# A change to a kernel

A Trainium2 kernel in Tile. Each change is traced through the code before it is run; then its result is given, and at the end why.

## The inputs

From the reference program:

~~~python
kernel_name = 'mk_decoder_preln_d2_seqx_r4_3b2358'
~~~

The reference program's inputs, by name, type and shape:

~~~text
x: float32 [16, 112, 512]
ctx_2048: float32 [16, 375, 512]
mask_BxSx4224_bf0: bool [16, 112, 1056]
L0_attn_weight_qkv: float32 [768, 512]
L0_attn_weight_proj: float32 [512, 512]
L0_xattn_ln_w: float32 [512]
L0_xattn_ln_b: float32 [512]
L0_xattn_wq: float32 [2048, 512]
L0_xattn_wq_scale: float32 []
L0_xattn_q_in_scale: float32 [512]
L0_xattn_wqx: float32 [2048, 512]
L0_xattn_wqx_scale: float32 []
L0_xattn_qx_in_scale: float32 [512]
L0_xattn_wk: float32 [1024, 512]
L0_xattn_wk_scale: float32 []
L0_xattn_k_in_scale: float32 [512]
L0_xattn_wv: float32 [1024, 512]
L0_xattn_wv_scale: float32 []
L0_xattn_v_in_scale: float32 [512]
L0_xattn_w_kv_x: float32 [2048, 512]
L0_xattn_qln_w: float32 [128]
L0_xattn_qln_b: float32 [128]
L0_xattn_kln_w: float32 [128]
L0_xattn_kln_b: float32 [128]
L0_xattn_qxln_w: float32 [128]
L0_xattn_qxln_b: float32 [128]
L0_xattn_kxln_w: float32 [128]
L0_xattn_kxln_b: float32 [128]
L0_xattn_wproj: float32 [512, 4096]
L0_xattn_proj_w_scale: float32 []
L0_xattn_proj_in_scale: float32 []
L0_xattn_proj_smooth: float32 [4096]
L0_ffn_gate_w: float32 [512, 8]
L0_ffn_w1: float32 [8, 512, 448]
L0_ffn_w2: float32 [8, 448, 512]
L0_ffn_w3: float32 [8, 512, 448]
L0_ffn_sw1: float32 [512, 448]
L0_ffn_sw2: float32 [448, 512]
L0_ffn_sw3: float32 [512, 448]
L0_ffn_expert_bias: float32 [8]
L1_attn_Wq: float32 [512, 512]
L1_attn_bq: float32 [512]
L1_attn_Wk: float32 [512, 512]
L1_attn_bk: float32 [512]
L1_attn_Wv: float32 [512, 512]
L1_attn_bv: float32 [512]
L1_attn_Wo: float32 [512, 512]
L1_attn_bo: float32 [512]
L1_xattn_wq: float32 [512, 512]
L1_xattn_wk: float32 [512, 512]
L1_xattn_wv: float32 [512, 512]
L1_xattn_wo: float32 [512, 512]
L1_ffn_W_up: float32 [2048, 512]
L1_ffn_W_gate: float32 [2048, 512]
L1_ffn_W_down: float32 [512, 2048]
~~~

## The kernel

This version passes the check below. Parts that the changes do not touch are left out, as marked.

~~~python
import math
from contextlib import ExitStack, contextmanager
import concourse.bass as bass
import concourse.tile as tile
from concourse import mybir
from concourse._compat import with_exitstack
from concourse.masks import make_identity
F32 = mybir.dt.float32
F32R = mybir.dt.float32r
BF16 = mybir.dt.bfloat16
U16 = mybir.dt.uint16
I32 = mybir.dt.int32
# ... lines 13 to 17 left out
P = 128
B, S, D = 16, 112, 512
SC = 375
CC = 125
NCH = 3
KC = D // P
# ... lines 24 to 26 left out
E, HID = 8, 448
HC = 112
MOE_WIDTHS = (KC * HID, KC * HID, 4 * D)
MT = (2 * B * S + E * (P - 1)) // P
# ... lines 31 to 33 left out
EPS = 1e-5
# ... lines 35 to 42 left out
class Ctx:
    @contextmanager
    def stage(self, name, **banks):
        pool = lambda n, **kw: self.tc.tile_pool(name=n, bufs=1, reuse_waits="tile", **kw)
        with pool(f"ps_{name}", space=PSUM) as self.psum, pool(name) as wk:
            self.banks = banks
            yield wk
def chunks(slot, at, c, n, rows=P):
    return slot[:rows, at : at + c * n].rearrange("p (c n) -> p c n", c=c)
def new_piece(k, what, dt=F32):
    return k.wpool.tile([P, PIECE], dt, tag="w", name=f"w_{what}", bufs=PIECES)
def load_piece(k, what, src):
    piece = new_piece(k, what)
    k.nc.sync.dma_start(out=piece[:, : src.shape[-1]], in_=src)
    return piece
def load_pieces(k, what, src, widths):
    pieces, at = [], 0
# ... lines 60 to 63 left out
def row_stats(k, rows, t):
    nc, n = k.nc, len(rows)
    st = k.small.tile([t, n, 6], F32, tag="bn_st", name="bn_st")
    mv = k.small.tile([t, n, 2], F32, tag="bn_mv", name="bn_mv")
    rs = k.small.tile([t, n], F32, tag="bn_rs", name="bn_rs")
# ... lines 69 to 73 left out
def normalize(k, dst, src, mv, rs, i):
    k.nc.vector.tensor_scalar(
        dst, src, mv[:, i, 0:1], rs[:, i : i + 1], ALU.subtract, ALU.mult
    )
def transposed(k, src, t):
    ps = k.psum.tile([P, KC, t], F32, tag="tr", name="ps_xt", bufs=k.banks["tr"])
    for c in range(KC):
        k.nc.tensor.transpose(ps[:, c, :], src[:, c * P : (c + 1) * P], k.ident[:t, :t])
    return ps
def block_xt(k, wk, rows, t):
    nc = k.nc
    xt = wk.tile([P, KC, len(rows) * t], F32, tag="xt", name="xt", bufs=1)
    mv, rs = row_stats(k, rows, t)
    for i, r in enumerate(rows):
        xn = wk.tile([t, D], F32, tag="xn", name="xn", bufs=2)
# ... lines 89 to 91 left out
class NarrowQuad:
    def __init__(self, k, wk, t, q, keys, v, dst, scale):
        self.k, self.wk, self.t, self.q, self.keys, self.v = k, wk, t, q, keys, v
        self.dst, self.scale = dst, scale
    def scores(self):
        k, nc, t, wk = self.k, self.k.nc, self.t, self.wk
        ps = k.psum.tile([t, 4, 512], F32, tag="quad", name="ps_s", bufs=1)
# ... lines 99 to 115 left out
        self.pr = []
        for r in range(4):
            sums = k.small.tile([t, 4], F32, tag="nq_s", name="nq_s")
            pr = wk.tile([t, 4, t], F32, tag="pr", name="pr", bufs=6)
            for j in range(4):
                nc.scalar.activation(
                    pr[:, j, :], ps[:, j, r * t : (r + 1) * t], AF.Exp, bias=mx[:, j, r : r + 1],
                    scale=self.scale, accum_out=sums[:, j : j + 1],
# ... lines 124 to 127 left out
    def transpose_probs(self, r):
        k, nc, t = self.k, self.k.nc, self.t
        ps = k.psum.tile([t, 4, t], F32, tag="tr", name="ps_pt", bufs=1)
        for j in range(4):
            nc.tensor.transpose(ps[:, j, :], self.pr[r][:, j, :], k.ident[:t, :t])
        self.pt = self.wk.tile([t, 4, t], F32, tag="ptt", name="ptt", bufs=2)
        nc.scalar.copy(self.pt, ps)
    def values(self, r):
        k, nc, t = self.k, self.k.nc, self.t
        if r == 0:
            self.av = k.psum.tile([P, 4, t], F32, tag="acc", name="ps_av", bufs=1)
        for j in range(4):
            nc.tensor.matmul(
                self.av[32 * j : 32 * j + 32, r, :], self.v(r, j), self.pt[:, j, :],
                start=True, stop=True,
            )
        if r == 3:
            nc.vector.tensor_copy(self.dst, self.av)
def narrow_attention(k, blocks):
    for step in blocks[0].before():
        step()
    todo, after = [], []
    for i, block in enumerate(blocks):
        todo += blocks[i + 1].before() if i + 1 < len(blocks) else []
        for group in range(block.groups):
            share = -(-len(todo) // (block.groups - group))
            quad = block.quad(group)
            quad.scores()
            for r in range(4):
                for _ in range(share // 4 + (r < share % 4)):
                    if todo:
                        todo.pop(0)()
                if r == 0 and after:
                    after.pop(0)()
                quad.transpose_probs(r)
                quad.values(r)
            after.append(lambda block=block, group=group: block.after(group))
    after.pop(0)()
# ... lines 166 to 176 left out
def out_rows(k, at, w, i, t, nk=KC):
    po = k.psum.tile([t, D], F32, tag="mm", name="ps_o", bufs=k.banks["mm"])
# ... lines 179 to 183 left out
class Attn0Block:
    def __init__(self, k, wk, first, groups):
        self.k, self.wk, self.first, self.groups = k, wk, first, groups
        self.rows = chunks(new_piece(k, "rows"), 0, GB, D)
        for i in range(groups):
            n = first + i
            k.nc.scalar.dma_start(
                out=self.rows[:, i, :], in_=k.a["x_sb"][n * P : (n + 1) * P, :]
            )
        self.rows = [self.rows[:, i, :] for i in range(groups)]
        self.at = {}
    def before(self):
        k, wk, nc, n = self.k, self.wk, self.k.nc, self.groups * P
        w0, w1, _ = k.weights["attn0"]
# ... lines 198 to 204 left out
        def wide(dst, w):
            ps = k.psum.tile([P, 512], F32, tag="mm", name="ps_q", bufs=2)
            for c in range(KC):
                nc.tensor.matmul(ps[:, :n], w[:, c], self.xt[:, c, :n], start=c == 0, stop=c == 3)
            nc.vector.tensor_copy(dst, ps[:, :n])
        def queries(g):
            wide(self.qt[:, g, :n], wq[:, :, g * P : (g + 1) * P])
        def values(i):
            pv = k.psum.tile([P, P], F32, tag="mm", name="ps_v", bufs=2)
            for c in range(KC):
                nc.tensor.matmul(
                    pv, self.xt[:, c, i * P : (i + 1) * P], wv[:, c, :], start=c == 0, stop=c == 3
                )
            nc.scalar.copy(self.vn[:, i, :], pv)
        return (
            [start, lambda: wide(self.kt[:, :n], wkk)]
            + [lambda g=g: queries(g) for g in range(4)]
            + [lambda i=i: values(i) for i in range(self.groups)]
            + ([lambda: first_weights(k, wk)] if self.first == GB else [])
        )
    def quad(self, i):
        self.at[i] = self.wk.tile([P, KC, P], F32, tag="at", name="at", bufs=2)
        tok = slice(i * P, (i + 1) * P)
# ... lines 228 to 231 left out
    def after(self, i):
        k, n = self.k, self.first + i
        po = out_rows(k, self.at[i], chunks(k.weights["attn0"][2], 0, KC, 512), 0, P)
        k.nc.vector.tensor_tensor(self.rows[i], self.rows[i], po, ALU.add)
        k.nc.sync.dma_start(out=k.x_dram[n * P : (n + 1) * P, :], in_=self.rows[i])
        last = n == B * S // P - 1
        for m in ([n - 1] if n else []) + ([n] if last else []):
            k.nc.sync.dma_start(
                out=k.x[m * P // B : (m + 1) * P // B],
# ... lines 241 to 247 stand in the diff
        mask = causal_mask(k, wk, P)
        m3 = mask.rearrange("p (a b) -> p a b", b=16)
        nc.gpsimd.affine_select(
            out=m3, in_=m3, pattern=[[16, 8], [0, 16]], compare_op=ALU.is_ge, fill=NEG,
            base=15, channel_multiplier=-1,
        )
        mask_to_bf(k, wk, mask)
        narrow_attention(
            k, [Attn0Block(k, wk, i, min(GB, total - i)) for i in range(0, total, GB)]
        )
def scaled_shift(k, dst, src, at):
    k.nc.scalar.activation(
        dst, src, AF.Identity, bias=k.vec[:, at + 1 : at + 2], scale=k.vec[:, at : at + 1]
    )
def rsqrt(k, dst, src, scale, bias):
    nc, n = k.nc, src.free_size()
    nc.gpsimd.tensor_scalar(dst, src, scale, bias, ALU.mult, ALU.add)
    nc.gpsimd.tensor_tensor(
        dst, dst, bc(k.minus_half[: dst.shape[0]], [dst.shape[0], n]), ALU.pow
    )
def round_fp8(k, wk, y, dst):
    nc = k.nc
    n = y.shape[1]
    m = wk.tile([P, n, S], BF16, tag="r8_m", name="r8_m", bufs=2)
    t = wk.tile([P, n, S], BF16, tag="r8_t", name="r8_t", bufs=2)
    nc.vector.tensor_scalar(y, y, FP8_MAX, -FP8_MAX, ALU.min, ALU.max)
    nc.vector.tensor_scalar(m.bitcast(U16), y.bitcast(U16), 0x7F80, None, ALU.bitwise_and)
    nc.vector.tensor_scalar(m, m, 2.0**-6, 1.5 * 2.0**4, ALU.max, ALU.mult)
    nc.vector.tensor_tensor(t, y, m, ALU.add)
    nc.gpsimd.tensor_tensor(dst, t, m, ALU.subtract)
class Weights:
    PARTS = {
        "self": (
            (0, 0, 512, 0, True), (1, 0, 256, 4, True), (1, 1024, 256, 8, False),
            (2, 0, 512, None, False),
        ),
        "cross": ((0, 0, 512, 12, True), (1, 0, 512, None, False)),
    }
    def __init__(self, k, what, q, wk):
        self.parts, self.raw = self.PARTS[what], 2 if what == "cross" and q else 3
        src = k.a[f"{what}_w"][q].rearrange("p (m n) -> p m n", n=PIECE)
        if what == "cross":
# ... lines 290 to 302 stand in the diff
        n = heads.shape[1]
        mean = k.small.tile([P, 16], F32, tag="w_mean", name="w_mean")[:, :n]
# ... lines 305 to 327 stand in the diff
def two_parts(k, out, lhs, w, first=True, last=True):
    n = w[0].shape[1]
    for c in range(n):
        for i in range(2):
            k.nc.tensor.matmul(
# ... lines 333 to 365 stand in the diff
    k.nc.sync.dma_start(out=y, in_=k.yx_dram[b])
    xq = wk.tile([P, KC, S], F32, tag="xqx", name="xqx", bufs=2)
# ... lines 368 to 383 stand in the diff
        nc.scalar.activation(sq[:, :4], pq, AF.Square)
        nc.vector.tensor_reduce(var[:, :4], sq[:, :4], AX.X, ALU.add)
        nc.scalar.activation(sq[:, 4:], pkv[:, :2, :], AF.Square)
        nc.vector.tensor_reduce(var[:, 4:], sq[:, 4:], AX.X, ALU.add)
        rsqrt(k, var, var, 1.0 / P, EPS)
        for at, n, ps in ((0, 4, pq), (4, 2, pkv[:, :2, :])):
            nc.vector.tensor_tensor(
                self.qk[:, at : at + n], ps, bc(var[:, at : at + n].unsqueeze(2), [S, n, P]),
                ALU.mult,
            )
        nc.scalar.copy(self.v, pkv[:, 2:, :])
    def transpose(self):
        k, wk, nc = self.k, self.wk, self.k.nc
# ... lines 397 to 410 stand in the diff
            )
        mx = k.small.tile([S, 4], F32, tag="su_m", name="su_m")
        sums = k.small.tile([S, 4], F32, tag="su_s", name="su_s")
        self.pr = wk.tile([S, 4, S], F32, tag="pr", name="pr", bufs=3)
        nc.vector.tensor_reduce(mx, ps, AX.X, ALU.max)
        nc.vector.tensor_scalar(mx, mx, -scale, None, ALU.mult)
        for h in range(4):
            nc.scalar.activation(
                self.pr[:, h, :], ps[:, h, :], AF.Exp, bias=mx[:, h : h + 1], scale=scale,
                accum_out=sums[:, h : h + 1],
            )
        nc.vector.reciprocal(sums, sums)
# ... lines 423 to 436 stand in the diff
                start=True, stop=True,
            )
        self.o = smooth_fp8(k, wk, av, 4 * self.q)
    def output(self):
        add_output(self.k, self.b, self.o, self.w.get(3))
def smooth_fp8(k, wk, av, h0):
    y = wk.tile([P, 4, S], BF16, tag="r8_y", name="r8_y", bufs=3)
    k.nc.vector.tensor_tensor(
        y, av, bc(k.r_smooth[:, h0 : h0 + 4].unsqueeze(2), [P, 4, S]), ALU.mult
    )
    o = wk.tile([P, 4, S], F32R, tag="r8_o", name="r8_o", bufs=2)
# ... lines 448 to 454 stand in the diff
    order, then = [], 0
    for b in range(B):
        order.append((0, b))
        while then < (b - 2) * 11 // 13:
            order.append((1, then))
            then += 1
    order += [(1, b) for b in range(then, B)]
# ... lines 462 to 500 stand in the diff
    mx = k.small.tile([t, 1], F32, tag="ex_m", name="ex_m", bufs=4)
    nc.vector.tensor_reduce(mx, src, AX.X, ALU.max)
    nc.vector.tensor_scalar(mx, mx, -scale, None, ALU.mult)
    nc.scalar.activation(dst, src, AF.Exp, bias=mx, scale=scale, accum_out=sums)
class CrossUnit:
    def __init__(self, k, wk, q, b, w):
        self.k, self.wk, self.q, self.b, self.w = k, wk, q, b, w
        self.xq = wk.tile([P, KC, S], F32R, tag="xq", name="xq", bufs=2)
        k.nc.sync.dma_start(out=self.xq.bitcast(F32), in_=k.xx_dram[b])
        self.ct = wk.tile([P, KC, SC], F32, tag="ct", name="ct", bufs=2)
        k.nc.sync.dma_start(out=self.ct, in_=k.a["ctx_t"][b])
    def normed(self, dst, src):
        k, nc = self.k, self.k.nc
        t, n = src.shape[:2]
        sq = self.wk.tile([P, 4, P], F32, tag="sq", name="sq", bufs=2)[:t, :n]
        var = k.small.tile([P, n], F32, tag=f"cu_v{n}", name="cu_v")[:t]
        nc.scalar.activation(sq, src, AF.Square)
        nc.vector.tensor_reduce(var, sq, AX.X, ALU.add)
        rsqrt(k, var, var, 1.0 / P, EPS)
        nc.vector.tensor_tensor(dst, src, bc(var.unsqueeze(2), [t, n, P]), ALU.mult)
    def queries(self):
        k, wk = self.k, self.wk
        pq = k.psum.tile([S, 4, P], F32, tag="mm", name="ps_q", bufs=3)
        two_parts(k, pq, lambda c: self.xq[:, c, :], self.w.get(0))
        self.qn = wk.tile([S, 4, P], F32, tag="qn", name="qn", bufs=1)
        self.normed(self.qn, pq)
    def keys_values(self, ch):
        k, wk, nc = self.k, self.wk, self.k.nc
        w = chunks(self.w.kv, 0, KC, 512)
        if ch == 0:
            self.kn = wk.tile([CC, NCH, 2, P], F32, tag="kn", name="kn", bufs=1)
            self.vn = wk.tile([CC, NCH, 2, P], F32, tag="vn", name="vn", bufs=2)
        pkv = k.psum.tile([CC, 4, P], F32, tag="mm", name="ps_kv", bufs=3)
        for c in range(KC):
            nc.tensor.matmul(
                pkv, self.ct[:, c, ch * CC : (ch + 1) * CC], w[:, c, :], start=c == 0, stop=c == 3
            )
        self.normed(self.kn[:, ch], pkv[:, 0:2, :])
        nc.scalar.copy(self.vn[:, ch], pkv[:, 2:4, :])
    def transpose(self):
        k, wk, nc = self.k, self.wk, self.k.nc
        self.qt = wk.tile([P, 4, S], F32, tag="qt", name="qt", bufs=2)
        ps = k.psum.tile([P, 4, S], F32, tag="tr", name="ps_t", bufs=2)
        for h in range(4):
            nc.tensor.transpose(ps[:, h, :], self.qn[:, h, :], k.ident[:S, :S])
        scaled_shift(k, self.qt, ps, V_QXLN)
        self.kt = wk.tile([P, 2, SC], F32, tag="kt", name="kt", bufs=2)
        for g in range(2):
            ps = k.psum.tile([P, NCH, CC], F32, tag="tr", name="ps_t", bufs=2)
            for ch in range(NCH):
                nc.tensor.transpose(ps[:, ch, :], self.kn[:, ch, g, :], k.ident[:CC, :CC])
            scaled_shift(k, self.kt[:, g, :], ps.rearrange("p a b -> p (a b)"), V_KXLN)
    def scores(self, heads):
        k, wk, nc = self.k, self.wk, self.k.nc
        if heads[0] == 0:
            self.pr = wk.tile([S, 4, SC], F32, tag="pr", name="pr", bufs=2)
        sums = k.small.tile([S, 2], F32, tag="cx_s", name="cx_s")
        for i, h in enumerate(heads):
            ps = k.psum.tile([S, SC], F32, tag="sc", name="ps_s", bufs=2)
            nc.tensor.matmul(ps, self.qt[:, h, :], self.kt[:, h // 2, :], start=True, stop=True)
            exp_rows(k, self.pr[:, h, :], ps, 1.0 / math.sqrt(P), sums[:, i : i + 1])
        nc.vector.reciprocal(sums, sums)
        for i, h in enumerate(heads):
            pr = self.pr[:, h, :]
            nc.vector.tensor_scalar(pr, pr, sums[:, i : i + 1], None, ALU.mult)
    def transpose_probs(self):
        k, wk, nc = self.k, self.wk, self.k.nc
        self.pt = wk.tile([CC, NCH, 4, S], F32, tag="pt", name="pt", bufs=2)
        for ch in range(NCH):
            ps = k.psum.tile([CC, 4, S], F32, tag="tr", name="ps_pt", bufs=2)
            for h in range(4):
                nc.tensor.transpose(
                    ps[:, h, :], self.pr[:, h, ch * CC : (ch + 1) * CC], k.ident[:S, :S]
                )
            nc.scalar.copy(self.pt[:, ch], ps)
    def values(self):
        k, wk, nc = self.k, self.wk, self.k.nc
        av = k.psum.tile([P, 4, S], F32, tag="sc", name="ps_av", bufs=2)
        for g in range(2):
            for ch in range(NCH):
                nc.tensor.matmul(
                    av[:, 2 * g : 2 * g + 2, :], self.vn[:, ch, g, :],
                    self.pt[:, ch, 2 * g : 2 * g + 2, :], start=ch == 0, stop=ch == NCH - 1,
                )
        self.o = smooth_fp8(k, wk, av, 16 + 4 * self.q)
    def output(self):
        add_output(self.k, self.b, self.o, self.w.get(1))
def stage_fp8_cross(k):
    with k.stage("s2b", mm=3, tr=2, sc=2, acc=1) as wk:
        units = []
        for n in range(4 * B + 2):
            q, b = divmod(n, B)
            new = last = None
            if q < 4:
                if b == 0:
                    w = k.next_w
                new = CrossUnit(k, wk, q, b, w)
                units.append(new)
                new.queries()
                new.keys_values(0)
            if 0 < n <= 4 * B:
                last = units[n - 1]
                last.scores((0, 1))
            if new:
                new.keys_values(1)
            if last:
                last.scores((2, 3))
            if new:
                new.keys_values(2)
            if last:
                last.transpose_probs()
            if n > 1:
                units[n - 2].output()
            if last:
                last.values()
# ... lines 616 to 622 stand in the diff
    nc = k.nc
    gw = wk.tile([P, KC, E], F32, tag="gw", name="gw")
    nc.sync.dma_start(out=gw, in_=k.a["L0_ffn_gate_w"].rearrange("(c p) e -> p c e", p=P))
    bias = wk.tile([S, E], F32, tag="gbias", name="gbias")
    nc.sync.dma_start(out=bias, in_=k.a["gate_bias"].partition_broadcast(S))
    sh = [S, B, E]
    new = lambda n: wk.tile(sh, F32, tag=n, name=n)
    one = lambda n: wk.tile([S, B], F32, tag=n, name=n)
    io, s, bs, c = (new(f"g_{n}") for n in ("io", "s", "bs", "c"))
    m, d = one("g_m"), one("g_d")
# ... lines 633 to 636 left out
    ps = k.psum.tile(sh, F32, tag="acc", name="ps_g", bufs=1)
# ... lines 638 to 645 left out
    nc.vector.tensor_tensor(s, ps, wide(m), ALU.subtract)
# ... lines 647 to 649 left out
    nc.vector.tensor_tensor(s, s, wide(d), ALU.mult)
    nc.vector.tensor_tensor(bs, s, bc(bias.unsqueeze(1), sh), ALU.add)
    hot, gate = [], []
    for i in range(2):
        nc.vector.tensor_reduce(m, bs, AX.X, ALU.max)
        nc.vector.tensor_tensor(c, bs, wide(m), ALU.is_equal)
        nc.vector.scalar_tensor_tensor(c, c, -64.0, io, ALU.mult, ALU.add)
        nc.vector.tensor_reduce(d, c, AX.X, ALU.min)
        eq, g = new(f"g_eq{i}"), one(f"g_g{i}")
        nc.vector.tensor_tensor(eq, c, wide(d), ALU.is_equal)
        if i == 0:
            nc.vector.scalar_tensor_tensor(bs, eq, NEG, bs, ALU.mult, ALU.add)
        nc.vector.tensor_tensor(c, s, eq, ALU.mult)
        nc.vector.tensor_reduce(g, c, AX.X, ALU.add)
        hot.append(eq)
        gate.append(g)
    return hot, gate
def prefix(k, wk, x, n, tag):
    step, i = 1, 0
    while step < n:
        y = wk.tile(list(x.shape), F32, tag=f"{tag}{i % 2}", name=tag)
        k.nc.vector.tensor_copy(y[:, :step], x[:, :step])
        k.nc.vector.tensor_tensor(y[:, step:], x[:, step:], x[:, : n - step], ALU.add)
        x, step, i = y, 2 * step, i + 1
    return x
def routes(k, wk, hot, gate):
    nc = k.nc
    sh = [S, B, E]
    new = lambda n, shape, dt=F32: wk.tile(shape, dt, tag=n, name=n)
    sel = new("g_c", sh)
    nc.vector.tensor_tensor(sel, hot[0], hot[1], ALU.add)
    lower, ones = new("lower", [S, S]), new("ones", [S, S])
# ... lines 682 to 686 left out
    within = k.psum.tile(sh, F32, tag="acc", name="ps_w", bufs=1)
    nc.tensor.matmul(within, lower, sel, start=True, stop=True)
    rank = new("g_s", sh)
    nc.vector.tensor_copy(rank, within)
    per_b = k.psum.tile(sh, F32, tag="acc", name="ps_b", bufs=1)
    nc.tensor.matmul(per_b, ones, sel, start=True, stop=True)
    tot = new("g_tot", sh)
# ... lines 694 to 696 left out
    steps = new("g_st", [S, B])
# ... lines 698 to 700 left out
    over = new("g_over", [S, E, B])
# ... lines 702 to 705 left out
    nt = new("g_nt", [S, E])
    nc.vector.tensor_reduce(nt, over, AX.X, ALU.add)
    end = prefix(k, wk, nt, E, "g_end")
    first = new("g_first", [S, E])
    nc.vector.tensor_tensor(first, end, nt, ALU.subtract)
    tiles = new("g_ti", [S, MT])
    nc.gpsimd.iota(
        tiles, pattern=[[1, MT]], base=0, channel_multiplier=0, allow_small_or_imprecise_dtypes=True
    )
    past = new("g_past", [1, MT, E])
# ... lines 716 to 718 left out
    exp_f, exp_i = new("g_ef", [1, MT]), new("g_ei", [1, MT], I32)
# ... lines 720 to 729 left out
    tab = k.psum.tile([P, 2, MT], F32, tag="acc", name="ps_tab", bufs=1)
    slots = []
    for i in range(2):
# ... lines 733 to 742 left out
        slot = new(f"g_slot{i}", [S, B], I32)
        nc.vector.scalar_tensor_tensor(slot, t, float(P), pos, ALU.mult, ALU.add)
        slots.append(slot)
        what = new(f"g_what", [S, B, 2, MT])
        at = what[:, :, 0, :]
# ... lines 748 to 778 left out
def shared_expert(k, wk, xt, g):
# ... lines 780 to 783 left out
    for f in range(4):
        cols = slice(f * HC, (f + 1) * HC)
        p1 = k.psum.tile([HC, NT], F32, tag="sc", name="ps_1", bufs=2)
        p3 = k.psum.tile([HC, NT], F32, tag="mm", name="ps_3", bufs=3)
# ... lines 788 to 797 left out
        po = k.psum.tile([S, D], F32, tag="mm", name="ps_o", bufs=3)
# ... lines 799 to 810 left out
    p1 = k.psum.tile([P, HID], F32, tag="sc", name="ps_1", bufs=2)
    p3 = k.psum.tile([P, HID], F32, tag="mm", name="ps_3", bufs=3)
# ... lines 813 to 818 left out
    nc.scalar.activation(sl, p1, AF.Silu, scale=gate)
# ... lines 820 to 824 left out
    ps = k.psum.tile([HC, 4, P], F32, tag="tr", name="ps_ht", bufs=2)
# ... lines 826 to 829 left out
    po = k.psum.tile([P, D], F32, tag="mm", name="ps_y", bufs=3)
# ... lines 831 to 835 left out
def stage_moe(k):
    nc = k.nc
    with k.stage("s3", mm=3, tr=2, sc=2, acc=1) as wk:
        xt = wk.tile([P, KC, B * S], F32, tag="xts", name="xts")
        for g in range(NB):
            rows = [k.x[:, g * GB + i, :] for i in range(GB)]
            mv, rs = row_stats(k, rows, S)
            for i in range(GB):
                b = g * GB + i
                xn = wk.tile([P, D], F32, tag="row", name="xn", bufs=5)[:S]
# ... lines 846 to 849 left out
        idx, weight, slots, expert = routes(k, wk, hot, gate)
        for g in range(NB // 2):
            shared_expert(k, wk, xt, g)
        for j in range(MT):
            e = nc.sync.value_load(expert[:, j : j + 1], min_val=0, max_val=E - 1)
            src = k.a["moe_w"][bass.ds(e, 1)].rearrange("o p n -> (o p) n")
# ... lines 856 to 863 left out
        for what in ("attn1", "cross1"):
# ... lines 865 to 870 left out
class Attn1Block:
    def __init__(self, k, wk, g, rows):
        self.k, self.wk, self.g, self.groups, self.bias = k, wk, g, GB, rows
        self.at = {}
    def before(self):
        k, wk, nc = self.k, self.wk, self.k.nc
# ... lines 877 to 886 left out
            ps = k.psum.tile([P, NT], F32, tag="mm", name="ps_q", bufs=2)
# ... lines 888 to 895 left out
        def values(i):
            self.vn[i] = wk.tile([S, D], F32, tag="vn", name="vn", bufs=7)
            pv = out_rows(k, self.xt, wv, i, S)
            nc.vector.tensor_tensor(self.vn[i], pv, self.bias[:, 0, :], ALU.add)
# ... lines 900 to 906 left out
        self.at[i] = self.wk.tile([P, KC, S], F32, tag="at", name="at", bufs=2)
# ... lines 908 to 924 left out
def stage_cross1(k):
    nc = k.nc
    wq, wkk, wv, wo = (chunks(w, 0, KC, D) for w in k.weights["cross1"])
    scale = 1.0 / math.sqrt(D)
    with k.stage("s5", mm=3, tr=2, sc=2, acc=1) as wk:
        k.ternary.scales(wk)
        todo = [(q, m) for q in (0, 1) for m in range(3)]
        for g in range(NB):
# ... lines 933 to 937 left out
                    pp = k.psum.tile([P, NT], F32, tag="mm", name="ps_p", bufs=3)
# ... lines 939 to 944 left out
            for i in range(GB):
# ... lines 946 to 957 left out
                ps = k.psum.tile([S, SC + S], F32, tag="sc", name="ps_s", bufs=2)
# ... lines 959 to 966 left out
                pr = wk.tile([S, SC + S], F32, tag="pr", name="pr", bufs=2)
# ... lines 968 to 971 left out
                pt = k.psum.tile([CC, 4, S], F32, tag="tr", name="ps_pt", bufs=2)
# ... lines 973 to 980 left out
                av = k.psum.tile([P, KC, S], F32, tag="acc", name="ps_av", bufs=1)
                for f in range(KC):
                    cols = slice(f * P, (f + 1) * P)
# ... lines 984 to 990 left out
                at = wk.tile([P, KC, S], F32, tag="at", name="at", bufs=2)
# ... lines 992 to 994 left out
class Ternary:
    def __init__(self, k, pool):
        self.k, self.w = k, {}
        self.sums = pool.tile([P, 3, FQ], F32, tag="t_sums", name="t_sums")
        self.s = pool.tile([P, 3], F32, tag="t_s", name="t_s")
        self.half = pool.tile([P, 2, 3], F32, tag="t_half", name="t_half")
    def part(self, q, m):
        return self.k.a["ffn_w"][q][:, PIECE * m : PIECE * (m + 1)]
# ... lines 1003 to 1012 left out
        pt = self.k.psum.tile([P, 3], F32, tag="acc", name="ps_tot", bufs=1)
# ... lines 1014 to 1029 left out
def stage_ffn(k):
    nc, t = k.nc, k.ternary
    with k.stage("s6", mm=3, tr=2, sc=2, acc=1) as wk:
        todo = [(q, m) for q in (2, 3) for m in range(3)]
        for g in range(NB):
            rows = [k.x[:, g * GB + i, :] for i in range(GB)]
            xt = wk.tile([P, 2, KC, NT], F32R, tag="xt", name="xt", bufs=2)
            mv, rs = row_stats(k, rows, S)
            for i, r in enumerate(rows):
                xn = wk.tile([S, D], F32, tag="xn", name="xn", bufs=2)
                normalize(k, xn, r, mv, rs, i)
                ps = k.psum.tile([P, KC, S], F32, tag="sc", name="ps_xt", bufs=2)
                for c in range(KC):
                    nc.tensor.transpose(ps[:, c, :], xn[:, c * P : (c + 1) * P], k.ident[:S, :S])
                tok = slice(i * S, (i + 1) * S)
                halves(k, xt[:, 0, :, tok], xt[:, 1, :, tok], ps)
            out = [
                k.psum.tile([S, D], F32, tag="mm" if i < 3 else "acc", name="ps_o", bufs=3 if i < 3 else 1)
                for i in range(GB)
            ]
            def down(n, h):
                q, f = divmod(n, 4)
                wd = chunks(t.w[q, 2], 0, 4, D)
                for i in range(GB):
                    for part in range(2):
                        nc.tensor.matmul(
                            out[i], h[:, part, i * S : (i + 1) * S], wd[:, f, :],
                            start=n == 0 and part == 0, stop=n == 4 * FQ - 1 and part == 1,
                        )
            for n in range(4 * FQ):
                q, f = divmod(n, 4)
                if todo and f == 0:
                    for m in range(3):
                        w = wk.tile([P, 2048], F32, tag="tern", name="tern", bufs=2)
                        t.load(wk, *todo.pop(0), w)
                cols = slice(f * P, (f + 1) * P)
                pu = k.psum.tile([P, NT], F32, tag="sc", name="ps_u", bufs=2)
                pg = k.psum.tile([P, NT], F32, tag="tr", name="ps_g", bufs=2)
                for m, pp in enumerate((pu, pg)):
                    w = chunks(t.w[q, m], 0, KC, 512)
                    for c in range(KC):
                        for part in range(2):
                            nc.tensor.matmul(
                                pp, w[:, c, cols], xt[:, part, c, :],
                                start=c == 0 and part == 0, stop=c == 3 and part == 1,
                            )
                sl = wk.tile([P, NT], F32, tag="sl", name="sl", bufs=2)
                nc.scalar.activation(sl, pu, AF.Silu, scale=t.s[:, 0:1])
                hf = wk.tile([P, NT], F32, tag="hf", name="hf", bufs=2)
                nc.vector.scalar_tensor_tensor(hf, pg, t.s[:, 1:2], sl, ALU.mult, ALU.mult)
# ... lines 1080 to 1085 left out
            for i in range(GB):
                b = g * GB + i
                xo = wk.tile([S, D], F32, tag="xo", name="xo", bufs=2)
                nc.vector.scalar_tensor_tensor(
                    xo, out[i], t.s[:S, 2:3], k.x[:, b, :], ALU.mult, ALU.add
                )
                nc.sync.dma_start(out=k.out[b], in_=xo)
STAGES = (
# ... lines 1094 to 1097 left out
def program(ctx: ExitStack, tc: tile.TileContext, a, out):
    nc = tc.nc
    k = Ctx()
    k.tc, k.nc, k.a, k.out, k.weights = tc, nc, a, out, {}
    const = ctx.enter_context(tc.tile_pool(name="const", bufs=1))
    k.wpool = ctx.enter_context(tc.tile_pool(name="weights", bufs=1))
    k.small = ctx.enter_context(tc.tile_pool(name="small", bufs=3))
    dram = ctx.enter_context(tc.tile_pool(name="dram", bufs=1, space=DRAM))
    k.x_dram = dram.tile([B * S, D], F32, tag="x_dram", name="x_dram")
    k.xn_dram = dram.tile([B * S, D], F32, tag="xn_dram", name="xn_dram")
    k.y_dram = dram.tile([MT * P, D], F32, tag="y_dram", name="y_dram")
    k.xq_dram = dram.tile([B, P, 3, KC, S], F32, tag="xq_dram", name="xq_dram")
    k.yx_dram = dram.tile([B, P, KC, S], BF16, tag="yx_dram", name="yx_dram")
# ... lines 1111 to 1123 left out
    k.c_proj = const.tile([P, 1], F32, tag="c_proj", name="c_proj")
    nc.vector.tensor_tensor(
        k.c_proj, k.scal[:, S_PIN : S_PIN + 1], k.scal[:, S_PW : S_PW + 1], ALU.mult
    )
    k.ternary = Ternary(k, const)
    k.x = const.tile([P, B, D], F32, tag="x", name="x")[:S]
    k.minus_half = const.tile([P, 1], F32, tag="mhalf", name="mhalf")
    nc.gpsimd.memset(k.minus_half, -0.5)
    k.q_gain, k.q_bias, k.w_cols = (
        const.tile([P, 16], F32, tag=n, name=n) for n in ("q_gain", "q_bias", "w_cols")
    )
    four = lambda v: v.rearrange("p (v c) -> p v c", v=4)
    for dst, at in ((k.q_gain, V_LNW), (k.q_bias, V_LNB)):
        row = bc(k.vec[:, at : at + KC].unsqueeze(1), [P, 4, KC])
        nc.vector.tensor_tensor(four(dst), four(k.r_ins), row, ALU.mult)
    nc.vector.tensor_tensor(
        four(k.w_cols), four(k.vec[:, V_INS : V_INS + 16]),
        bc(k.scal[:, S_WQ : S_WQ + 4].unsqueeze(2), [P, 4, KC]), ALU.mult,
    )
    k.weights["attn0"] = load_pieces(k, "attn0", a["attn0_w"], (2048, 1024, 2048))
    for stage in STAGES:
        stage(k)
def laid_out(i):
    import numpy as np
    c = np.ascontiguousarray
    def kxm(w):
        n, kk = w.shape
        return w.T.reshape(kk // P, P, n).transpose(1, 0, 2)
    def pack(*parts):
        return np.concatenate([w.reshape(P, -1) for w in parts], axis=1)
    qkv = i["L0_attn_weight_qkv"].reshape(4, 192, D)
    q0, k0, v0 = (qkv[:, lo:hi].reshape(-1, D) for lo, hi in ((0, 128), (128, 160), (160, 192)))
    q0 = q0.reshape(4, 4, 32, D).transpose(1, 0, 2, 3).reshape(D, D)
    o0 = i["L0_attn_weight_proj"].reshape(D, 4, 4, 32).transpose(0, 2, 1, 3).reshape(D, D)
    wkv, wproj = i["L0_xattn_w_kv_x"], i["L0_xattn_wproj"]
# ... lines 1159 to 1167 left out
    def cross_w(q):
        kv = np.concatenate([four(wkv[:1024], q), four(wkv[1024:], q)])
        at = 2048 + 512 * q
        return pack(kxm(four(i["L0_xattn_wqx"], q)), kxm(kv), kxm(wproj[:, at : at + 512]))
    def ffn_w(q):
        return pack(kxm(four(up, q)), kxm(four(gate, q)), kxm(down[:, 512 * q : 512 * (q + 1)]))
    cols = [i["L0_xattn_ln_w"], i["L0_xattn_ln_b"]]
    cols += [i[f"L0_xattn_{n}_in_scale"] for n in ("q", "k", "v", "qx")]
    cols += [i[f"L0_xattn_{n}ln_{x}"] for n in ("q", "k", "qx", "kx") for x in "wb"]
    cols += [i["L0_xattn_proj_smooth"], i["L1_attn_bq"], i["L1_attn_bk"]]
    scalars = ("wq_scale", "wk_scale", "wv_scale", "wqx_scale", "proj_in_scale", "proj_w_scale")
    got = {
        "x_sb": i["x"].transpose(1, 0, 2).reshape(B * S, D),
# ... lines 1181 to 1186 left out
        "vecs": np.concatenate([v.reshape(-1, P).T for v in cols], axis=1),
# ... lines 1188 to 1191 left out
    for what, names in (("attn1", "attn_W"), ("cross1", "xattn_w")):
        got[f"{what}_w"] = np.stack([kxm(i[f"L1_{names}{n}"]).reshape(P, -1) for n in "qkvo"])
    def expert_w(w1, w3, w2):
        w2 = np.pad(w2.reshape(4, HC, D).transpose(1, 0, 2), ((0, P - HC), (0, 0), (0, 0)))
# ... lines 1196 to 1201 left out
def kernel(**inputs):
# ... lines 1203 to 1205 left out
    arrays = laid_out({n: np.asarray(v) for n, v in inputs.items()})
# ... lines 1207 to 1211 left out
    out = nc.dram_tensor("out", (B, S, D), F32, kind="ExternalOutput").ap()
# ... lines 1213 to 1216 left out
~~~

## The check

Each version is built for the chip and then run in the instruction-level simulator with its race detector on. The run must end, and the outputs must be finite and agree with the reference within bounds. A version can fail by a data race, a semaphore race, a deadlock, NaN or inf, wrong values, a read of memory that it has not written, or a refusal by the build. The simulator fills memory that was never written with NaN and refuses most reads of bytes that still belong to an earlier tile. Tile gives a tile its slot at its first write; tiles of one tag take their slots in the order in which the code first writes them, while other ready work may be reordered; a deadlock over slots is found when the kernel is built.

## Change 1, to the kernel above

~~~diff
--- before.py
+++ after.py
@@ -241,7 +241,7 @@
                 in_=k.x_dram[m * P : (m + 1) * P, :].rearrange("(s b) d -> s b d", b=B),
             )
 def first_weights(k, wk):
-    k.next_w = [Weights(k, "self", 0, wk)]
+    k.next_w = [Weights(k, "self", 0, wk).step(12)]
 def stage_attn0(k):
     nc, total = k.nc, B * S // P
     with k.stage("s1", mm=2, tr=1, acc=1, quad=4) as wk:
@@ -290,13 +290,21 @@
             self.kv = load_piece(k, "kv", src[:, 1])
             for c in range(4):
                 self.center(k, self.kv[:, 512 * c : 512 * c + 256])
-        self.hi, self.lo = [], []
+        self.hi, self.lo, self.todo = {}, {}, []
         for n, m in enumerate((0, 2) if what == "cross" else range(3)):
-            self.hi.append(new_piece(k, what, F32R))
-            self.lo.append(new_piece(k, what, F32R))
             for part in self.parts:
                 if part[0] == n:
-                    self.part(k, wk, src[:, m], *part)
+                    for first in range(0, 4 * part[2], 512):
+                        self.todo.append(
+                            (n, lambda m=m, part=part, first=first: self.part(
+                                k, wk, what, src[:, m], first, *part
+                            ))
+                        )
+    def step(self, count, pieces=3):
+        while count and self.todo and self.todo[0][0] < pieces:
+            self.todo.pop(0)[1]()
+            count -= 1
+        return self
     @staticmethod
     def center(k, w):
         nc, heads = k.nc, w.rearrange("p (h d) -> p h d", d=P)
@@ -305,23 +313,22 @@
         nc.vector.tensor_reduce(mean, heads, AX.X, ALU.add)
         nc.vector.tensor_scalar(mean, mean, 1.0 / P, None, ALU.mult)
         nc.vector.tensor_tensor(heads, heads, bc(mean.unsqueeze(2), [P, n, P]), ALU.subtract)
-    def part(self, k, wk, src, n, at, width, scale, centered):
+    def part(self, k, wk, what, src, first, n, at, width, scale, centered):
         nc = k.nc
-        for first in range(0, 4 * width, 512):
-            raw = wk.tile([P, 512], F32, tag="raw", name="raw", bufs=self.raw)
-            cols = slice(at + first, at + first + 512)
-            nc.sync.dma_start(out=raw, in_=src[:, cols])
-            for i in range(0, 512, width):
-                c = (first + i) // width
-                col = k.c_proj if scale is None else k.w_cols[:, scale + c : scale + c + 1]
-                nc.scalar.activation(
-                    raw[:, i : i + width], raw[:, i : i + width], AF.Copy, scale=col
-                )
-            if centered:
-                self.center(k, raw)
-            hi, lo = self.hi[n][:, cols], self.lo[n][:, cols]
-            nc.scalar.copy(hi, raw)
-            nc.gpsimd.tensor_tensor(lo, raw, hi.bitcast(F32), ALU.subtract)
+        if n not in self.hi:
+            self.hi[n], self.lo[n] = new_piece(k, what, F32R), new_piece(k, what, F32R)
+        raw = wk.tile([P, 512], F32, tag="raw", name="raw", bufs=self.raw)
+        cols = slice(at + first, at + first + 512)
+        nc.sync.dma_start(out=raw, in_=src[:, cols])
+        for i in range(0, 512, width):
+            c = (first + i) // width
+            col = k.c_proj if scale is None else k.w_cols[:, scale + c : scale + c + 1]
+            nc.scalar.activation(raw[:, i : i + width], raw[:, i : i + width], AF.Copy, scale=col)
+        if centered:
+            self.center(k, raw)
+        hi, lo = self.hi[n][:, cols], self.lo[n][:, cols]
+        nc.scalar.copy(hi, raw)
+        nc.gpsimd.tensor_tensor(lo, raw, hi.bitcast(F32), ALU.subtract)
     def get(self, part):
         n, at, width = self.parts[part][:3]
         return [chunks(w, at, 4, width) for w in (self.hi[n], self.lo[n])]
@@ -333,33 +340,45 @@
                 out, lhs(c), w[i][:, c, :], start=first and c == 0 and i == 0,
                 stop=last and c == n - 1 and i == 1,
             )
-def quantize(k, wk, b):
-    nc = k.nc
-    x = k.x[:, b, :]
-    st = k.small.tile([S, 6], F32, tag="qz_st", name="qz_st")
-    mv = k.small.tile([S, 2], F32, tag="qz_mv", name="qz_mv")
-    rs = k.small.tile([S, 1], F32, tag="qz_rs", name="qz_rs")
-    nc.vector.bn_stats(st, x)
-    nc.vector.bn_aggr(mv, st)
-    rsqrt(k, rs, mv[:, 1:2], 1.0 + EPS, EPS * EPS)
-    xn = wk.tile([S, D], F32, tag="xn", name="xn", bufs=2)
-    nc.vector.tensor_scalar(xn, x, mv[:, 0:1], rs, ALU.subtract, ALU.mult)
-    ps = transposed(k, xn, S)
+class Quantized:
+    def __init__(self, k, wk, b):
+        self.k, self.wk, self.b = k, wk, b
+    def normalize(self):
+        k, nc = self.k, self.k.nc
+        x = k.x[:, self.b, :]
+        st = k.small.tile([S, 6], F32, tag="qz_st", name="qz_st")
+        mv = k.small.tile([S, 2], F32, tag="qz_mv", name="qz_mv")
+        rs = k.small.tile([S, 1], F32, tag="qz_rs", name="qz_rs")
+        nc.vector.bn_stats(st, x)
+        nc.vector.bn_aggr(mv, st)
+        rsqrt(k, rs, mv[:, 1:2], 1.0 + EPS, EPS * EPS)
+        self.xn = self.wk.tile([S, D], F32, tag="xn", name="xn", bufs=2)
+        nc.vector.tensor_scalar(self.xn, x, mv[:, 0:1], rs, ALU.subtract, ALU.mult)
+    def scaled(self):
+        k, wk, nc = self.k, self.wk, self.k.nc
+        ps = transposed(k, self.xn, S)
+        self.y = []
+        for first, n in ((0, 2), (2, 1), (3, 1)):
+            y = wk.tile([P, n * KC, S], BF16, tag=f"y_{first}", name="y", bufs=1)
+            for i in range(n * KC):
+                at = KC * first + i
+                nc.scalar.activation(
+                    y[:, i, :], ps[:, i % KC, :], AF.Identity, bias=k.q_bias[:, at : at + 1],
+                    scale=k.q_gain[:, at : at + 1],
+                )
+            self.y.append(y)
+        nc.sync.dma_start(out=k.yx_dram[self.b], in_=y)
+    def rounded(self):
+        k, wk = self.k, self.wk
+        xq = wk.tile([P, 3, KC, S], F32R, tag="xq", name="xq", bufs=3)
+        for first, n in ((0, 2), (2, 1)):
+            to = xq[:, first : first + n].rearrange("p v c s -> p (v c) s")
+            round_fp8(k, wk, self.y[first // 2], to)
+        k.nc.sync.dma_start(out=k.xq_dram[self.b], in_=xq.bitcast(F32))
+        return xq
+def quantized(k, wk, b):
     xq = wk.tile([P, 3, KC, S], F32R, tag="xq", name="xq", bufs=3)
-    for first, n in ((0, 2), (2, 1), (3, 1)):
-        y = wk.tile([P, n * KC, S], BF16, tag="r8_y", name="r8_y", bufs=3)
-        for i in range(n * KC):
-            at = KC * first + i
-            nc.scalar.activation(
-                y[:, i, :], ps[:, i % KC, :], AF.Identity, bias=k.q_bias[:, at : at + 1],
-                scale=k.q_gain[:, at : at + 1],
-            )
-        if first < 3:
-            to = xq[:, first : first + n].rearrange("p v c s -> p (v c) s")
-            round_fp8(k, wk, y, to)
-        else:
-            nc.sync.dma_start(out=k.yx_dram[b], in_=y)
-    nc.sync.dma_start(out=k.xq_dram[b], in_=xq.bitcast(F32))
+    k.nc.sync.dma_start(out=xq.bitcast(F32), in_=k.xq_dram[b])
     return xq
 def quantize_cross(k, wk, b):
     y = wk.tile([P, KC, S], BF16, tag="r8_y", name="r8_y", bufs=3)
@@ -368,16 +387,17 @@
     round_fp8(k, wk, y, xq)
     k.nc.sync.dma_start(out=k.xx_dram[b], in_=xq)
 class SelfUnit:
-    def __init__(self, k, wk, q, b, w, xq):
-        self.k, self.wk, self.q, self.b, self.w, self.xq = k, wk, q, b, w, xq
-    def project(self):
-        k, wk, nc, xq = self.k, self.wk, self.k.nc, self.xq
+    def __init__(self, k, wk, q, b):
+        self.k, self.wk, self.q, self.b = k, wk, q, b
+    def project(self, w, xq):
+        k, wk, nc = self.k, self.wk, self.k.nc
+        self.w = w
         pq = k.psum.tile([S, 4, P], F32, tag="mm", name="ps_q", bufs=3)
         two_parts(k, pq, lambda c: xq[:, 0, c, :], self.w.get(0))
         pkv = k.psum.tile([S, 4, P], F32, tag="mm", name="ps_kv", bufs=3)
         for i in (1, 2):
             two_parts(k, pkv[:, 2 * i - 2 : 2 * i, :], lambda c: xq[:, i, c, :], self.w.get(i))
-        self.v = wk.tile([S, 2, P], F32, tag="v", name="v", bufs=4)
+        self.v = wk.tile([S, 2, P], F32, tag="v", name="v", bufs=5)
         sq = wk.tile([S, 6, P], F32, tag="sq", name="sq", bufs=1)
         var = k.small.tile([S, 6], F32, tag="su_v", name="su_v")
         self.qk = wk.tile([S, 6, P], F32, tag="qk", name="qk", bufs=2)
@@ -397,14 +417,14 @@
         self.qt = wk.tile([P, 4, S], F32, tag="qt", name="qt", bufs=2)
         self.kt = wk.tile([P, 2, S], F32, tag="kt", name="kt", bufs=2)
         for dst, h0, n, at in ((self.qt, 0, 4, V_QLN), (self.kt, 4, 2, V_KLN)):
-            ps = k.psum.tile([P, n, S], F32, tag="tr", name="ps_t", bufs=2)
+            ps = k.psum.tile([P, n, S], F32, tag="sc", name="ps_t", bufs=k.banks["sc"])
             for h in range(n):
                 nc.tensor.transpose(ps[:, h, :], self.qk[:, h0 + h, :], k.ident[:S, :S])
             scaled_shift(k, dst, ps, at)
     def scores(self):
         k, wk, nc = self.k, self.wk, self.k.nc
         scale = 1.0 / math.sqrt(P)
-        ps = k.psum.tile([S, 4, S], F32, tag="sc", name="ps_s", bufs=2)
+        ps = k.psum.tile([S, 4, S], F32, tag="sc", name="ps_s", bufs=k.banks["sc"])
         for h in range(4):
             nc.tensor.matmul(
                 ps[:, h, :], self.qt[:, h, :], self.kt[:, h // 2, :], start=True, stop=True
@@ -423,14 +443,14 @@
         nc.gpsimd.tensor_tensor(self.pr, self.pr, bc(sums.unsqueeze(2), [S, 4, S]), ALU.mult)
     def transpose_probs(self):
         k, wk, nc = self.k, self.wk, self.k.nc
-        ps = k.psum.tile([S, 4, S], F32, tag="tr", name="ps_pt", bufs=2)
+        ps = k.psum.tile([S, 4, S], F32, tag="sc", name="ps_pt", bufs=k.banks["sc"])
         for h in range(4):
             nc.tensor.transpose(ps[:, h, :], self.pr[:, h, :], k.ident[:S, :S])
         self.pt = wk.tile([S, 4, S], F32, tag="pt", name="pt", bufs=2)
         nc.scalar.copy(self.pt, ps)
     def values(self):
         k, wk, nc = self.k, self.wk, self.k.nc
-        av = k.psum.tile([P, 4, S], F32, tag="sc", name="ps_av", bufs=2)
+        av = k.psum.tile([P, 4, S], F32, tag="sc", name="ps_av", bufs=k.banks["sc"])
         for g in range(2):
             nc.tensor.matmul(
                 av[:, 2 * g : 2 * g + 2, :], self.v[:, g, :], self.pt[:, 2 * g : 2 * g + 2, :],
@@ -448,7 +468,8 @@
     round_fp8(k, wk, y, o)
     return o
 def add_output(k, b, o, w):
-    acc = k.psum.tile([S, D], F32, tag="acc", name="ps_acc", bufs=1)
+    tag = "acc" if "acc" in k.banks else "sc"
+    acc = k.psum.tile([S, D], F32, tag=tag, name="ps_acc", bufs=k.banks[tag])
     two_parts(k, acc, lambda h: o[:, h, :], w)
     k.nc.vector.tensor_tensor(k.x[:, b, :], k.x[:, b, :], acc, ALU.add)
 def self_order():
@@ -462,39 +483,43 @@
     return order + [(q, b) for q in (2, 3) for b in range(B)]
 def stage_fp8_self(k):
     nc = k.nc
-    with k.stage("s2a", mm=3, tr=2, sc=2, acc=1) as wk:
-        units, weights, order = [], k.next_w, self_order()
+    with k.stage("s2a", mm=3, tr=1, sc=4) as wk:
+        order = self_order()
         total = len(order)
-        for n in range(total + 3):
-            at = lambda i: units[n - i] if 0 <= n - i < total else None
-            if n < total:
-                q, b = order[n]
-                if q == 0:
-                    xq = quantize(k, wk, b)
-                else:
-                    xq = wk.tile([P, 3, KC, S], F32R, tag="xq", name="xq", bufs=3)
-                    nc.sync.dma_start(out=xq.bitcast(F32), in_=k.xq_dram[b])
-                units.append(SelfUnit(k, wk, q, b, weights[q], xq))
-                units[n].project()
-            if at(1):
-                at(1).scores()
-            if at(2):
-                at(2).transpose_probs()
-            if at(3):
-                at(3).output()
-                if n == 4:
-                    weights.append(Weights(k, "self", 1, wk))
-                q, b = order[n - 3]
-                if b == B - 1 and q < 3:
-                    weights.append(
-                        Weights(k, "self", q + 2, wk) if q < 2 else Weights(k, "cross", 0, wk)
-                    )
-                if q == 2:
-                    quantize_cross(k, wk, b)
-            if at(2):
-                at(2).values()
-            if at(0):
-                at(0).transpose()
+        units = [SelfUnit(k, wk, q, b) for q, b in order]
+        inputs = {n: Quantized(k, wk, b) for n, (q, b) in enumerate(order) if q == 0}
+        weights = k.next_w + [Weights(k, "self", q, wk) for q in (1, 2, 3)]
+        weights.append(Weights(k, "cross", 0, wk))
+        last = [order.index((q, B - 1)) for q in range(4)]
+        def at(n):
+            return units[n] if 0 <= n < total else None
+        with k.tc.manual_schedule(engines={mybir.EngineType.PE}):
+            for n in range(-2, total + 4):
+                if n + 2 in inputs:
+                    inputs[n + 2].normalize()
+                if n + 1 in inputs:
+                    inputs[n + 1].scaled()
+                if n >= -1 and n + 1 < total:
+                    new = inputs[n + 1].rounded() if n + 1 in inputs else quantized(k, wk, order[n + 1][1])
+                if at(n):
+                    units[n].project(weights[order[n][0]], xq)
+                xq = new if n >= -1 else None
+                if at(n - 1):
+                    units[n - 1].transpose()
+                if at(n - 2):
+                    units[n - 2].scores()
+                if at(n - 3):
+                    units[n - 3].transpose_probs()
+                if at(n - 4):
+                    units[n - 4].output()
+                if at(n - 3):
+                    units[n - 3].values()
+                weights[1].step(3)
+                for q in range(3):
+                    if n >= last[q]:
+                        weights[q + 2].step(3, 3 if n >= last[q] + 4 else 2)
+                if at(n - 4) and order[n - 4][0] == 2:
+                    quantize_cross(k, wk, order[n - 4][1])
         k.next_w = weights[-1]
 def exp_rows(k, dst, src, scale, sums):
     nc, t = k.nc, dst.shape[0]
@@ -616,7 +641,7 @@
             if new:
                 new.transpose()
             if b == 2 and q < 3:
-                k.next_w = Weights(k, "cross", q + 1, wk)
+                k.next_w = Weights(k, "cross", q + 1, wk).step(8)
             if b == 2 and q == 3:
                 k.weights["shared"] = load_pieces(k, "shared", k.a["shared_w"], MOE_WIDTHS)
 def gates(k, wk, xts):
~~~

### Trace

1. The diff, hunk by hunk.
 - `first_weights`: q=0 weights now built with `.step(12)`; tag "w".
 - `Weights.__init__`: `hi`, `lo` become dicts, chunk work is queued in `todo`; `step` runs it. The context line `self.kv = load_piece(k, "kv", ...)` stays eager.
 - `part`: one 512-column chunk per call; pieces made at first use; tag "raw".
 - `Quantized`, `quantized`: tags "xn", "y_0", "y_2", "y_3", "xq", "tr"; DRAM `yx_dram`, `xq_dram`.
 - `SelfUnit`: `w` and `xq` move to `project`; "v" bufs 5; PSUM tiles move from "tr" to "sc".
 - `add_output`: "acc", or "sc" if there is no "acc".
 - `stage_fp8_self`: banks mm=3, tr=1, sc=4; all `Weights` made up front; PE order fixed by `manual_schedule`.
 - `stage_fp8_cross`: `.step(8)`.

2. Counts in `step`. Self: `4 * part[2]` in strides of 512 gives 4, 2, 2, 4, so 12 chunks; cross gives 4 + 4 = 8. `.step(12)` and `.step(8)` empty `todo`, with n below 3. The lambdas bind `m`, `part`, `first` by default; their call matches the signature `(k, wk, what, src, first, n, at, width, scale, centered)`. The last chunk of (1,1024,256) covers columns 1536 to 2047, inside the piece. Closed.

3. PSUM. 3 + 1 + 4 = 8 banks. The largest tile is [112, 4, 128] fp32, 2048 bytes, one bank. "mm" and "sc" pass explicit counts, and `transposed` uses `k.banks["tr"]` = 1; its reader `scaled` consumes it before the next trip's transposes. Each "sc" tile has a reader in its own step, and four slots rotate. Does `add_output` in s2b change? There "acc" is in `banks`, count 1, as before.

4. Software pipeline. At n=-2: `inputs[0].normalize()`, `xq = None`. At n=-1: `inputs[1].normalize()`, `inputs[0].scaled()`, `new = inputs[0].rounded()`, then `xq = new`. At n=0: unit 0 projects with that `xq`. At the end, `new` is stale but `at(n)` is None, so nothing reads it. `output` of unit n-4 reads the `o` written in trip n-1 by `values`; present. The order begins (0,0)…(0,4), (1,0), since at b=4 `(4 - 2) * 11 // 13` is 1. So (1,0) has index 5, and its `quantized` read of `xq_dram[0]` in trip 4 follows the write in trip -1. `y` in `scaled` ends as the third tile, the cross version, which is the one sent to `yx_dram`. These names hold.

5. Tag "w", the riskiest buffer since the weights were reordered. A self set takes hi and lo for n = 0, 1, 2: six slots. Q=0 holds six at entry. The constructors for q=1, 2, 3 take none. Then `Weights(k, "cross", 0, wk)` runs `self.kv = load_piece(...)` at once: one slot, first written by that DMA, before any q=1 chunk. Its last reader is `keys_values` in s2b, `w = chunks(self.w.kv, 0, KC, 512)`. So kv keeps its slot through s2a. Next `weights[1].step(3)` in trips -2, -1, 0, 1 makes q=1's six pieces. Demand: 6 + 1 + 6 = 13. Formerly kv was loaded after unit (2,15), so 6 + 6 = 12 sufficed.

6. Does `PIECES` give 13? Its line is left out, but s2b bounds it. `PIECE` is 2048: `self.hi[n]` chunks cover 4*512 columns, and `ffn_w` packs 2048-column parts sliced by `PIECE * m`. One piece is 8192 bytes per partition. s2b tiles in bytes: xq 3584, ct 12000, sq 4096, qn 2048, kn 3072, vn 6144, qt 3584, kt 6000, pr 12000, pt 10752, r8_y 2688, r8_o 3584, r8_m 1792, r8_t 1792, raw 4096 (two buffers for q>0). Sum 77232. `k.x` adds 16*512*4 = 32768: 110000. The Trainium skill's SBUF page gives about 208 KiB usable; about 102,800 remain. Twelve pieces take 98304 and leave about 4,500 for the other const and small tiles; thirteen take 106496 and do not fit. From below, the passing kernel needs twelve: (1,0) runs between q=0 units. The ffn stage's `t.w[q, m]`, 4 by 3, also names twelve. Thus `PIECES` is 12.

7. Can a slot come free in time? Slots: q=0 six, kv one, q=1 hi/lo 0, hi/lo 1 and hi 2: twelve. The thirteenth request is q=1's lo 2, made at its first n=2 chunk in trip 0 or 1 (chunks 9 to 12 fall in trip 1). It needs the release of a q=0 piece. Those pieces are read by `project` up to unit (0,15) and by `output` four trips later. kv is released only in s2b. The attn0 pieces and row pieces are already gone or about to go and add nothing beyond the twelve.

8. What waits on lo 2? `output` of (1,0) calls `add_output(..., self.w.get(3))`, part 3 being `(2, 0, 512, ...)`, reading hi and lo of n=2. Index 5 puts it in trip 9. Could PE run the remaining q=0 projections first? `manual_schedule(engines={mybir.EngineType.PE})` names PE, so PE takes the code order; besides, the residual updates and rotating tiles chain the units. Unit (0,15) lies far past index 9. So output (1,0) waits on lo 2, lo 2 on a q=0 release, and that on project (0,15), which stands behind output (1,0). A cycle.

9. Remaining places. s2a space: tiles about 75.6 KB, below s2b's sum, so no refusal there. `step(3, 2)` for later sets holds back n=2 until `last[q] + 4`, which suits twelve slots for two sets only, with none for kv.

10. Forecast: the slot cycle is met on every schedule and at build time, before any data question. The only uncertainty is the unseen `PIECES`, bounded to 12 by step 6. A deadlock over the "w" slots is expected.

Verdict before the run: it deadlocks (chance of passing: 10 in 100).

### Result

The version deadlocked.

~~~text
DeadlockException: Deadlock detected!
Tile w_self_2418 (needed by I-2423, InstTensorTensor from kernel.py::331) is waiting for a slot of tag 'w' of pool 'weights' (bufs=12); all of that tag's slots are held by w_kv_2177, w_self_2206, w_self_2207, w_self_2294, w_self_2295, w_self_2417, w_self_748, w_self_749, w_self_786, w_self_787, w_self_820, w_self_821.
Tile raw_2535 (needed by I-2536, InstDMACopy from kernel.py::322) is waiting for a slot of tag 'raw' (without tag= or offset=, a tile's tag is its name) of pool 's2a' (bufs=3); all of that tag's slots are held by raw_2419, raw_2525, raw_2530.
Tile xn_3884 (needed by I-3885, InstTensorScalarPtr from kernel.py::356) is waiting for a slot of tag 'xn' (without tag= or offset=, a tile's tag is its name) of pool 's2a' (bufs=2); all of that tag's slots are held by xn_3530, xn_3776.
Tile qz_mv_4655 (needed by I-4658, InstBNStatsAggregate from kernel.py::353) is waiting for a slot of tag 'qz_mv' (without tag= or offset=, a tile's tag is its name) of pool 'small' (bufs=3); all of that tag's slots are held by qz_mv_3878, qz_mv_4163, qz_mv_4409.
If the tiles on a line above must be live at the same time, raise bufs= for their tag or give some of them another tag.
  line 1238, in kernel: with tile.TileContext(nc) as tc:
~~~

## Trying a fix

Steps 5, 7 and 8 found this fault: `w_kv_2177` is among the twelve holders of tag 'w', so the request of `w_self_2418` (bufs=12) waits. A repair must request kv only after q=2's last pieces are released, as the final gated entry of `todo`, with `step(8)` raised to nine.

~~~diff
--- before.py
+++ after.py
@@ -287,8 +287,4 @@
         self.parts, self.raw = self.PARTS[what], 2 if what == "cross" and q else 3
         src = k.a[f"{what}_w"][q].rearrange("p (m n) -> p m n", n=PIECE)
-        if what == "cross":
-            self.kv = load_piece(k, "kv", src[:, 1])
-            for c in range(4):
-                self.center(k, self.kv[:, 512 * c : 512 * c + 256])
         self.hi, self.lo, self.todo = {}, {}, []
         for n, m in enumerate((0, 2) if what == "cross" else range(3)):
@@ -301,4 +297,10 @@
                             ))
                         )
+        if what == "cross":
+            self.todo.append((2, lambda: self.load_kv(k, src[:, 1])))
+    def load_kv(self, k, src):
+        self.kv = load_piece(k, "kv", src)
+        for c in range(4):
+            self.center(k, self.kv[:, 512 * c : 512 * c + 256])
     def step(self, count, pieces=3):
         while count and self.todo and self.todo[0][0] < pieces:
@@ -642,5 +644,5 @@
                 new.transpose()
             if b == 2 and q < 3:
-                k.next_w = Weights(k, "cross", q + 1, wk).step(8)
+                k.next_w = Weights(k, "cross", q + 1, wk).step(9)
             if b == 2 and q == 3:
                 k.weights["shared"] = load_pieces(k, "shared", k.a["shared_w"], MOE_WIDTHS)
~~~

Sets q=0 and q=1 now fill exactly twelve slots. The cross set takes four pieces after `project` of unit 47, and kv waits for trip 51, where `output` of unit 47 stands before the steps. Nine entries finish before s2b, and two cross sets there need ten slots. No tile grows. The remaining risk is a rotation or space fault in the new pipeline that this deadlock hid; the counts of `v`, `qt`, `pr` and "sc" appear sufficient. Chance of passing: 84 in 100.

The patched version passed the check.

The run confirms that tag `w` now fits and that no second fault fails the check; the patched version was not run on a chip. The patch cures the fault. "must request kv only after q=2's last pieces are released" is too strong: an earlier kv with a tighter cap on the cross pieces would also fit. Given up is kv's early load, now in trip 51. No run tested `step(9)` alone, though eight would leave kv unloaded.

## Why change 1 failed

The rule, from the code and the message, is that all pieces whose last readers are still ahead must fit the slots of their tag, unless a reader that frees one can run without waiting for the waiting piece. Before the change, the cross set was built only after the output of (2,15), and kv with it, so it never met q=0 and q=1 together.

On a chip. The build stops while the instructions are being ordered, so no program exists and nothing reaches a chip.

The trace in hindsight. Steps 5 to 8 decided it, and the run bears them out.

Step 7 has a false count: "chunks 9 to 12 fall in trip 1". At three chunks a trip from trip -2, trip 0 runs chunks 7 to 9 and trip 1 runs 10 to 12. Chunk 9 is the first n=2 chunk, so the request for `lo` 2 stands in trip 0.

Step 6 bounded `PIECES`, whose line is left out; the message settles it. The second concern, step 9's missing room for kv beside two sets, is met in the patched version without a lower cap. From `last[2]` the q=3 set, q=2's last pair and four cross pieces make 6 + 2 + 4 = 12. In trip 51 that pair has had its last reader, and kv makes 6 + 4 + 1 = 11.

To carry over. When weight loading is split into deferred steps, check for any load left eager in the constructor and add its slot, up to its last reader, to the sets alive together. Compare that peak with the tag's `bufs`, and see whether the releasing reader stands behind the waiting tile's own reader, for instance in a fixed engine order, through a chain of data or through rotating tiles of another tag.
